# A change to a kernel

A Trainium2 kernel in raw Bass. Each change is traced through the code before it is run; then its result is given, and at the end why.

## The inputs

From the reference program:

~~~python
kernel_name = 'mk_xattn_ffn_d2_seqx_r4_27c215'
~~~

The reference program's inputs, by name, type and shape:

~~~text
x: float32 [16, 256, 256]
ctx_2048: float32 [16, 256, 512]
itok_Bx1_68_817: int32 [16, 1]
mask_BxS2_if0: int32 [16, 256]
L0_xattn_b: float32 [256]
L0_ffn_ln1_w: float32 [256]
L0_ffn_ln1_b: float32 [256]
L0_ffn_ln2_w: float32 [256]
L0_ffn_ln2_b: float32 [256]
L0_ffn_Wqkv: float32 [256, 768]
L0_ffn_bqkv: float32 [768]
L0_ffn_Wo: float32 [256, 256]
L0_ffn_bo: float32 [256]
L0_ffn_gate_W: float32 [256, 8]
L0_ffn_fc1_w: float32 [8, 1024, 256]
L0_ffn_fc1_b: float32 [8, 1024]
L0_ffn_fc2_w: float32 [8, 256, 1024]
L0_ffn_fc2_b: float32 [8, 256]
L1_xattn_W_in: float32 [256, 256]
L1_xattn_b_in: float32 [256]
L1_xattn_g_res: float32 [256]
L1_xattn_g_init: float32 [512]
L1_ffn_kernel: bfloat16 [256, 256]
L1_ffn_input_scale: float32 [1]
L1_ffn_kernel_scale: float32 [1]
L1_ffn_bias: bfloat16 [256]
~~~

## The kernel

This version passes the check below. Parts that the changes do not touch are left out, as marked.

~~~python
import math
from contextlib import ExitStack
import concourse.bass as bass
from concourse import mybir
F32 = mybir.dt.float32
BF16 = mybir.dt.bfloat16
I32 = mybir.dt.int32
U32 = mybir.dt.uint32
ALU = mybir.AluOpType
ACT = mybir.ActivationFunctionType
AX = mybir.AxisListType
P = 128
B, S, D = 16, 256, 256
DC = 512
H, DH = 16, 16
NT = B * S // P
QT = S // P
# ... lines 18 to 38 left out
        self.sem, self.names, self.n = sem, names.split(), len(names.split())
    def at(self, name, b):
        return b * self.n + self.names.index(name) + 1
class Turn:
# ... lines 43 to 45 left out
    def b(self, lag):
        return self.i - lag
    def on(self, lag):
        return self.loop or 0 <= self.i - lag < B
# ... lines 50 to 70 left out
def attention_phase(nc, io, keep, sem):
# ... lines 72 to 75 left out
    res, gap, place, base, cf, cb = (keep[n] for n in ("res", "gap", "place", "base", "cf", "cb"))
    xs = keep["xs"]
    rows, kext, any4, lncol = keep["rows"], keep["kext"], keep["any4"], keep["lncol"]
    with ExitStack() as ctx:
        def sb(name, shape, dt=F32):
            return ctx.enter_context(nc.sbuf_tensor(name, shape, dt))
        ctxb = sb("ctxb", [P, QT, DC])
# ... lines 83 to 117 left out
        tb = [ctx.enter_context(nc.psum_tensor(f"tb{n}", [P, 512], F32)) for n in range(2)]
        s1 = [ctx.enter_context(nc.psum_tensor(f"s1_{n}", [P, 2, S], F32)) for n in range(2)]
        s2 = [ctx.enter_context(nc.psum_tensor(f"s2_{n}", [P, 2, S], F32)) for n in range(2)]
        ob = ctx.enter_context(nc.psum_tensor("ob", [P, 4, S], F32))
# ... lines 122 to 146 left out
        def passed(eng, steps, name, t, lag, back=0):
            if t.ref - lag - back >= 0:
                eng.wait_ge(steps.sem, steps.at(name, t.b(lag) - back))
                if t.loop and (eng is nc.gpsimd or eng is nc.vector and name in ("stats", "stats2")):
                    eng.sem_inc(s_seen[eng.engine], 1)
# ... lines 152 to 173 left out
        def parity(b):
            return bass.ds(b % 2, 1)
        TOK = lambda t, lag: bass.ds(t.b(lag) * QT, QT)
        block = ctx.enter_context(nc.Block())
        n_load = 3
        @block.sync
        def _(sp):
            def load_ctx(t, lag):
                passed(sp, XD0, "stats", t, lag, 1)
                sp.dma_start(res[:, TOK(t, lag), :], io["x"][bass.ds(t.b(lag), 1)].rearrange("o (t p) d -> p (o t) d", p=P)).then_inc(s_x, 16)
                passed(sp, XD0, "klo", t, lag, 1)
                passed(sp, XP1, "v", t, lag, 1)
                sp.dma_start(ctxb[:], io["ctx"][bass.ds(t.b(lag), 1)].rearrange("o (t p) d -> p (o t) d", p=P)).then_inc(s_ctx, 16)
            load_ctx(Turn(0), 0)
            for dst, src in (
                (wqkv[:], io["wqkv"].rearrange("(k p) n -> p k n", p=P)),
                (wo[:], io["wo"].rearrange("(k p) n -> p k n", p=P)),
                (wgate[:], io["wgate"].rearrange("(k p) n -> p k n", p=P)),
            ):
                sp.dma_start(dst, src).then_inc(s_load, 16)
            load_ctx(Turn(1), 0)
            sp.wait_ge(s_set, 2)
            spare = NTILE - TOPK * B * S // SLOTS
            for n in range(spare):
                sp.dma_start(xs[E * REGION + n * SLOTS:E * REGION + (n + 1) * SLOTS, :].rearrange("(s p) d -> p s d", p=P),
                             empty[:].unsqueeze(1).broadcast_to((P, ST, D))).then_inc(s_empty, 16)
            with sp.Fori(2, B) as b:
                load_ctx(Turn(b, 2), 0)
            sp.wait_ge(s_empty, 16 * spare)
        @block.gpsimd
        def _(pool):
# ... lines 205 to 217 left out
            def x_norm(t, lag):
                r = rs["x"]
                passed(pool, XD0, "aggr", t, lag)
                pool.tensor_scalar(r[:, 0, :], mv["x"][:, :, 1], EPS, None, ALU.add).then_inc(XP0.sem, 1)
# ... lines 222 to 224 left out
                pool.tensor_tensor(r[:, 2, :], r[:, 1, :], any4[:, bass.ds(t.b(lag), 1)].broadcast_to((P, QT)), ALU.mult).then_inc(XP0.sem, 1)
# ... lines 226 to 233 left out
            def x_kext(t, lag):
                src = kext[:, bass.ds(t.b(lag), 1), :, :]
                for tt in range(QT):
                    last = pool.tensor_copy(ks["x"][:, tt, :, 48:52], src[:, :, tt, :].broadcast_to((P, H, 4)))
                last.then_inc(XP0.sem, 1)
            def x_v(t, lag):
# ... lines 240 to 242 left out
                pool.tensor_copy(v1["x"][:, :, :, 0:DH],
                                 ctxb[:, :, D:DC].rearrange("p t (h d) -> p t h d", h=H)).then_inc(XP1.sem, 1)
            def x_sum(t, lag):
                t_wait_read(pool, t, "x_back1", lag)
                pool.tensor_tensor(res[:, TOK(t, lag), :], res[:, TOK(t, lag), :], att["x"][:], ALU.add).then_inc(XP1.sem, 1)
            def c_norm(t, lag):
                r, v = rs["c"], mv["c"][:, :, 1]
                passed(pool, CD1, "aggr", t, lag)
                pool.tensor_scalar(r[:, 0, :], v, EPS, None, ALU.add).then_inc(CP1.sem, 1)
# ... lines 252 to 254 left out
                pool.tensor_tensor(r[:, 2, :], r[:, 1, :], r[:, 1, :], ALU.mult).then_inc(CP1.sem, 1)
                passed(pool, CP1, "r1sq", t, lag)
                pool.tensor_tensor(r[:, 3, :], r[:, 2, :], v, ALU.mult).then_inc(CP1.sem, 1)
                passed(pool, CP1, "v2", t, lag)
                pool.tensor_scalar(r[:, 4, :], r[:, 3, :], EPS, None, ALU.add).then_inc(CP1.sem, 1)
# ... lines 260 to 262 left out
                pool.tensor_tensor(r[:, 6, :], r[:, 5, :], r[:, 1, :], ALU.mult).then_inc(CP1.sem, 1)
            def c_norm2(t, lag):
                passed(pool, CD2, "aggr2", t, lag)
                pool.tensor_scalar(rs2[:, 0, :], mv2[:, :, 1], EPS, None, ALU.add).then_inc(CP2.sem, 1)
                passed(pool, CP2, "veps2", t, lag)
                pool.tensor_tensor(rs2[:, 1, :], rs2[:, 0, :], halfneg[:], ALU.pow).then_inc(CP2.sem, 1)
            def c_sum(t, lag):
                t_wait_read(pool, t, "c_wo", lag)
                pool.tensor_tensor(res[:, TOK(t, lag), :], res[:, TOK(t, lag), :], xp[:], ALU.add).then_inc(CP2.sem, 1)
            def r_scatter(t, lag):
                passed(pool, RD, "placeu", t, lag)
                for k in range(TOPK):
                    for tt in range(QT):
                        n = k * QT + tt
                        pool.indirect_dma_start(xs[:, :], bass.IndirectOffsetOnAxis(placeu[:, n:n + 1], 0), xh2[:, tt, :], None)\
                            .then_inc(s_rows, 16)
            def turn(t):
                if t.on(0):
                    x_v(t, 0)
                if t.on(1):
                    c_norm(t, 1)
                if t.on(3):
                    r_scatter(t, 3)
                if t.on(1):
                    split_copies("c", t, 1, "kq")
                if t.on(-1):
# ... lines 289 to 291 left out
                if t.on(2):
                    c_norm2(t, 2)
                    c_sum(t, 2)
                if t.on(0):
# ... lines 296 to 299 left out
        def _(act):
# ... lines 301 to 340 left out
            def c_xt(t, lag):
                t_wait_full(act, t, "c_xt", lag)
                src = tb[bank_of["c_xt"]][:].rearrange("p (k s) -> p k s", k=KD)
                for k in range(KD):
                    last = act.activation(nxt[:, k, :], src[:, k, :], ACT.Identity, scale=lncol[:, 0, k:k + 1], bias=lncol[:, 1, k:k + 1])
# ... lines 346 to 354 left out
            def turn(t):
                x, c1, c2, x_next = t.on(0), t.on(1), t.on(2), t.on(-1)
# ... lines 357 to 393 left out
        def _(v):
            v.wait_ge(s_set, 2)
            def stats(k, t, lag):
# ... lines 397 to 400 left out
                for tt in range(QT):
                    last = v.bn_stats(st[k][:, tt, :], res[:, bass.ds(t.b(lag) * QT + tt, 1), :].rearrange("p o d -> p (o d)"))
# ... lines 403 to 408 left out
            def x_q(t, lag):
                passed(v, XP0, "rq", t, lag)
                passed(v, XA0, "qhi", t, lag, 1)
                for tt in range(QT):
                    last = v.tensor_scalar(qf["x"][:, tt, :], res[:, bass.ds(t.b(lag) * QT + tt, 1), :], mv["x"][:, tt, 0:1],
                                           rs["x"][:, 2, tt:tt + 1], ALU.subtract, ALU.mult)
# ... lines 415 to 446 left out
            def normalize(k, t, lag, tiles):
                for qq in tiles:
# ... lines 449 to 455 left out
                    v.tensor_tensor(att[k][:, qq, :].rearrange("p (h d) -> p h d", h=H), view[:, :, 0:DH],
                                    rden[k][:, qq, :].unsqueeze(2).broadcast_to((P, H, DH)), ALU.mult).then_inc(t_free[bank_of[name]], 1)
# ... lines 458 to 461 left out
            def c_center(t, lag, dst, factor):
                if factor == 6:
                    passed(v, CP1, "r12", t, lag)
                for tt in range(QT):
                    last = v.tensor_scalar(dst[:, :, tt, :], res[:, bass.ds(t.b(lag) * QT + tt, 1), :], mv["c"][:, tt, 0:1],
                                           rs["c"][:, factor, tt:tt + 1], ALU.subtract, ALU.mult)
                last.then_inc(CD1.sem, 1)
            def c_nt(t, lag):
# ... lines 470 to 472 left out
                for k in range(KD):
                    last = v.tensor_scalar(n2[:, k, :], src[:, k, :], lncol[:, 2, k:k + 1], lncol[:, 3, k:k + 1], ALU.mult, ALU.add)
# ... lines 475 to 480 left out
            def c_xp(t, lag):
                t_wait_full(v, t, "c_wo", lag)
                passed(v, CP2, "x2", t, lag, 1)
                v.tensor_tensor(xp[:].rearrange("p t d -> p (t d)").unsqueeze(1), tb[bank_of["c_wo"]][:].unsqueeze(1),
                                xin[:, parity(t.b(lag))].rearrange("p o t d -> p o (t d)"), ALU.add).then_inc(t_free[bank_of["c_wo"]], 1)
# ... lines 486 to 495 left out
            def c_xh2(t, lag):
# ... lines 497 to 499 left out
                for tt in range(QT):
                    last = v.tensor_scalar(xh2[:, tt, :], xp[:, tt, :], mv2[:, tt, 0:1], rs2[:, 1, tt:tt + 1], ALU.subtract, ALU.mult)
                last.then_inc(CD2.sem, 1)
            def r_choose(t, lag, piece):
# ... lines 504 to 520 left out
                if piece == 3:
                    passed(v, RD, "idf", t, lag)
                    v.tensor_tensor(chosen[:].rearrange("p k t e -> p (k t) e"),
                                    cf[:, CF_IOTA:CF_IOTA + E].unsqueeze(1).broadcast_to((P, TOPK * QT, E)),
                                    idf[:].rearrange("p k t -> p (k t)").unsqueeze(2).broadcast_to((P, TOPK * QT, E)), ALU.is_equal).then_inc(RD.sem, 1)
                    passed(v, RD, "chosen", t, lag)
                    v.tensor_tensor(hot[:], chosen[:, 0], chosen[:, 1], ALU.add).then_inc(RD.sem, 1)
            def r_place(t, lag, piece):
                if piece == 0:
# ... lines 530 to 532 left out
                    v.tensor_tensor(rank[:], cnt[:, 0:QT, :], base[:].unsqueeze(1).broadcast_to((P, QT, E)), ALU.add).then_inc(RD.sem, 1)
                    passed(v, RD, "rank", t, lag)
                    v.tensor_tensor(base[:], cnt[:, QT, :], base[:], ALU.add).then_inc(t_free[bank_of["r_cnt"]], 1)
                    for k in range(TOPK):
                        last = v.tensor_tensor(picked[:, k], chosen[:, k], rank[:], ALU.mult)
                    last.then_inc(RD.sem, 1)
                if piece == 1:
                    passed(v, RD, "picked", t, lag)
                    v.tensor_reduce(placef[:], picked[:].rearrange("p k t e -> p (k t) e"), AX.X, ALU.add).then_inc(RD.sem, 1)
                if piece == 2:
# ... lines 543 to 545 left out
                    v.tensor_scalar(placeu[:], placef[:], -1.0, None, ALU.add).then_inc(RD.sem, 1)
                    v.tensor_scalar(place[:, bass.ds(t.b(lag), 1), :], placef[:].unsqueeze(1), -1.0, None, ALU.add).then_inc(RD.sem, 1)
            def turn(t):
                x, c1, c2, r, x_next = t.on(0), t.on(1), t.on(2), t.on(3), t.on(-1)
# ... lines 550 to 559 left out
                for n in range(STEPS):
# ... lines 561 to 564 left out
                    if c1 and n == 4:
                        c_center(t, 1, xh[:].unsqueeze(1), 6)
                    if r and 6 <= n < 9:
                        r_place(t, 3, n - 6)
                    if c1 and n == 10:
                        c_center(t, 1, xin[:, parity(t.b(1))], 1)
# ... lines 571 to 613 left out
        def _(pe):
# ... lines 615 to 757 left out
            def turn(t):
                x, c1, c2 = t.on(0), t.on(1), t.on(2)
# ... lines 760 to 767 left out
                for n in range(STEPS):
# ... lines 769 to 774 left out
                    if t.on(3) and n == 4:
# ... lines 776 to 826 left out
def setup_phase(nc, io, keep, sem):
    cf, cb, rows, res = keep["cf"], keep["cb"], keep["rows"], keep["res"]
    kext, any4, kq, bounds = keep["kext"], keep["any4"], keep["kq"], keep["bounds"]
    with ExitStack() as ctx:
        def sb(name, shape, dt=F32):
            return ctx.enter_context(nc.sbuf_tensor(name, shape, dt))
# ... lines 833 to 844 left out
        ginit = sb("ginit", [P, D])
        ends = ctx.enter_context(nc.psum_tensor("ends", [P, QT, B], F32))
# ... lines 847 to 849 left out
        loads = (
            (cf[:], io["cf"]), (cb[:], io["cb"]),
            (rows_f[:], io["rows"].rearrange("(p n) -> p n", p=P)), (seq_i[:], io["seq"].partition_broadcast(P)),
            (bcol[:], io["b"]),
            (scales[:, 0:1], io["s_in"].partition_broadcast(P)), (scales[:, 1:2], io["s_k"].partition_broadcast(P)),
            (kw[:], io["kern"].rearrange("(k p) n -> p k n", p=P)),
            (len_i[:], io["lens"]),
            (ginit[:], io["ginit"].partition_broadcast(P)),
            (keep["bias"][:], io["bias"].partition_broadcast(P)),
            (keep["lncol"][:], io["lncol"]),
        )
        block = ctx.enter_context(nc.Block())
        @block.sync
        def _(sp):
            for dst, src in loads:
                sp.dma_start(dst, src).then_inc(s_load, 16)
            sp.wait_ge(s_dve, 5)
            for part in range(3):
                sp.dma_start(rows_d[part].rearrange("(p n) -> p n", p=P), rows_m[:, part, :]).then_inc(s_parts, 16)
            sp.wait_ge(s_parts, 48)
            sp.dma_start(rows[:], rows_d[:, :]).then_inc(s_parts, 16)
            sp.wait_ge(s_parts, 64)
# ... lines 872 to 879 left out
        def _(v):
# ... lines 881 to 892 left out
            after(v.tensor_scalar(any4[:], seq_f[:], 0.0, DH ** -0.5, ALU.is_gt, ALU.mult))
# ... lines 894 to 899 left out
            for tt in range(QT):
                after(v.tensor_scalar(msk[:, tt, :], seq_f[:], cf[:, CF_ROW + tt:CF_ROW + tt + 1], NEG_BIG, ALU.is_le, ALU.mult))
                for part in range(3):
                    after(v.tensor_scalar(kext[:, :, tt, part], any_f[:], bpf[:, part, tt:tt + 1], None, ALU.mult))
                after(v.tensor_tensor(kext[:, :, tt, 3], msk[:, tt, :], any_f[:], ALU.mult))
            after(v.tensor_copy(keep["base"][:], cf[:, CF_REG:CF_REG + E]))
            after(v.reciprocal(rscale[:], scales[:]))
            after(v.tensor_copy(keep["r_in"][:], rscale[:, 0:1]))
            after(v.tensor_tensor(keep["s_out"][:], scales[:, 0:1], scales[:, 1:2], ALU.mult))
            after(v.tensor_scalar(kwf[:], kw[:], rscale[:, 1:2], None, ALU.mult))
            after(v.tensor_single_scalar(kexp[:].bitcast(I32), kwf[:].bitcast(I32), 0x7F800000, op=ALU.bitwise_and))
            after(v.tensor_scalar(kbig[:], kexp[:], 2.0 ** -6, C20, ALU.max, ALU.mult))
            after(v.tensor_tensor(ksum[:], kwf[:], kbig[:], ALU.add))
            after(v.tensor_tensor(kq[:], ksum[:], kbig[:], ALU.subtract))
            after(v.tensor_scalar(keep["ginit"][:], ginit[:], math.exp(-PATCH_EPS), None, ALU.mult))
            v.wait_ge(s_ends, 1)
            after(v.tensor_scalar(bounds[:, 0], ends[:], -1.0, None, ALU.add))
            after(v.tensor_scalar(bounds[:, 1], ends[:], -1.0 + S, None, ALU.add))
def expert_phase(nc, io, keep, sem):
    cf, cb, rows, lncol, base, xs, ys = (keep[n] for n in ("cf", "cb", "rows", "lncol", "base", "xs", "ys"))
# ... lines 920 to 924 left out
    with ExitStack() as ctx:
        def sb(name, shape, dt=F32):
            return ctx.enter_context(nc.sbuf_tensor(name, shape, dt))
# ... lines 928 to 945 left out
        pt = ctx.enter_context(nc.psum_tensor("pt", [P, KD, SLOTS], F32))
        hb = [ctx.enter_context(nc.psum_tensor(f"hb{n}", [P, 512], F32)) for n in range(NH)]
        yb = [ctx.enter_context(nc.psum_tensor(f"yb{n}", [P, 512], F32)) for n in range(ST)]
# ... lines 949 to 955 left out
        block = ctx.enter_context(nc.Block())
# ... lines 957 to 968 left out
        def rows_of(a, r, n):
            return a[bass.ds(r, n), :].rearrange("(s p) d -> p s d", p=P)
        def weight_parts(e):
            one, rows_each = bass.ds(e, 1), CHUNK // D
            parts = [(io["fc1"][one, k * P:(k + 1) * P, :].rearrange("o p f -> p (o f)"), [w[:, one, k, :] for w in w1]) for k in range(KD)]
            for n in range(0, FT, rows_each):
                parts.append((io["fc2"][one, n * P:(n + rows_each) * P, :].rearrange("o (k p) d -> p (o k) d", p=P),
# ... lines 976 to 980 left out
        def pad(eng, experts):
            eng.wait_ge(s_zero, 1)
            eng.wait_ge(s_tab, FILLED)
            for e in experts:
                r = eng.value_load(pad_u[0:1, e:e + 1], min_val=e * REGION, max_val=e * REGION + B * S)
                eng.dma_start(rows_of(xs, r, SLOTS), zeros[:].unsqueeze(1).broadcast_to((P, ST, D))).then_inc(s_padded, 16)
        @block.sync
        def _(sp):
            for n, (src, _) in enumerate(weight_parts(0)):
                sp.dma_start(as_part(first[n], n), src).then_inc(s_first[n], 16)
            sp.dma_start(b1[:], io["fc1b"]).then_inc(s_b1, 16)
            pad(sp, range(0, E // 2))
            sp.wait_ge(s_padded, 16 * E)
            sp.wait_ge(s_tab, TABLE)
            def load_x(j, n, h):
                r = sp.value_load(row_u[0:1, bass.ds(j, 1)], min_val=0, max_val=NROWS - SLOTS)
                wait(sp, s_t, j - 1)
                sp.dma_start(xt[n][:], rows_of(xs, r, SLOTS)).then_inc(s_xt[n], 16)
            tiles_loop(sp, load_x)
            for n in range(2):
                sp.wait_ge(s_out[n], 16 * ((NTILE + 1 - n) // 2))
        @block.gpsimd
        def _(pool):
            pool.memset(zeros[:], 0.0).then_inc(s_zero, 1)
            def split_weights(e):
                for n, (src, (high, low)) in enumerate(weight_parts(e)):
                    done = e * (2 * PARTS) + 2 * n
                    got = as_part(wf[:], n).unsqueeze(1)
# ... lines 1009 to 1021 left out
        def _(act):
            act.activation(eg[:], keep["gap"][:], ACT.Exp).then_inc(s_eg, 1)
            pad(act, range(E // 2, E))
            for n, (_, (high, _)) in enumerate(weight_parts(0)):
                act.wait_ge(s_first[n], 16)
                act.activation(high, as_part(first[n], n).unsqueeze(1), ACT.Copy).then_inc(s_high0, 1)
# ... lines 1028 to 1034 left out
            def body(j, n, h):
                e = act.value_load(ex7[0:1, bass.ds(j, 1)], min_val=0, max_val=E - 1)
                for f in range(FT):
                    act.wait_ge(s_h, j * FT + f + 1)
                    wait(act, s_lo, j * FT + f + 1 - NH)
                    act.activation(hf[:, f % NH, :], hb[f % NH][:, 0:SLOTS], ACT.Gelu, bias=b1[:, bass.ds(e * FT + f, 1)]).then_inc(s_gelu, 1)
# ... lines 1041 to 1050 left out
        def _(v):
# ... lines 1052 to 1059 left out
            after(v.tensor_scalar(tiles_i[:], fill[:], float(SLOTS - 1), None, ALU.add))
            after(v.tensor_single_scalar(tiles_i[:], tiles_i[:], SLOTS.bit_length() - 1, op=ALU.arith_shift_right))
            after(v.tensor_copy(tiles[:], tiles_i[:]))
            after(v.tensor_tensor_scan(ends[:], one8[:], tiles[:], 0.0, ALU.mult, ALU.add))
            after(v.tensor_copy(starts[:, 0:1], cf[:, CF_REG:CF_REG + 1]))
            after(v.scalar_tensor_tensor(out=starts[:, 1:E + 1], in0=ends[:], scalar=-float(SLOTS), in1=cf[:, CF_REG + 1:CF_REG + E + 1],
                                         op0=ALU.mult, op1=ALU.add))
            number = cf[0:1, CF_IOTA:CF_IOTA + NTILE]
            after(v.tensor_tensor(ended, number.unsqueeze(2).broadcast_to((1, NTILE, E)),
                                  ends[0:1, :].unsqueeze(1).broadcast_to((1, NTILE, E)), ALU.is_ge))
            after(v.tensor_reduce(ex[:], ended, AX.X, ALU.add))
            after(v.tensor_tensor(is_ex[:], cf[0:1, CF_IOTA:CF_IOTA + E + 1].unsqueeze(1).broadcast_to((1, NTILE, E + 1)),
                                  ex[:].unsqueeze(2).broadcast_to((1, NTILE, E + 1)), ALU.is_equal))
            after(v.tensor_tensor(is_ex[:], is_ex[:], starts[0:1, :].unsqueeze(1).broadcast_to((1, NTILE, E + 1)), ALU.mult))
            after(v.tensor_reduce(row[:], is_ex[:], AX.X, ALU.add))
            after(v.scalar_tensor_tensor(out=row[:], in0=number, scalar=float(SLOTS), in1=row[:], op0=ALU.mult, op1=ALU.add))
# ... lines 1076 to 1078 left out
            for n, (_, (high, low)) in enumerate(weight_parts(0)):
                v.wait_ge(s_high0, n + 1)
                v.wait_ge(s_first[n], 16)
                v.tensor_tensor(low, as_part(first[n], n).unsqueeze(1), high, ALU.subtract).then_inc(s_split, 2)
            def weigh(j):
                v.wait_ge(s_t, j + 1)
                for k in range(KD):
                    last = v.tensor_scalar(nf[:, k, :], pt[:, k, :], lncol[:, 2, k:k + 1], lncol[:, 3, k:k + 1], ALU.mult, ALU.add)
# ... lines 1087 to 1103 left out
            after(v.tensor_scalar(den[:], eg[:], 1.0, None, ALU.add))
            after(v.reciprocal(keep["g1"][:], den[:]))
            after(v.tensor_tensor(keep["g2"][:], eg[:], keep["g1"][:], ALU.mult))
            place = keep["place"][:].rearrange("p b n -> p (b n)")
            after(v.tensor_scalar(shift[:], tiles[:], float(SLOTS), -float(REGION), ALU.mult, ALU.add))
            after(v.tensor_copy(moved, place))
            for e in range(1, E):
                after(v.tensor_scalar(move, place, float(e * REGION), shift[:, e - 1:e], ALU.is_ge, ALU.mult))
                after(v.tensor_tensor(moved, moved, move, ALU.add))
            after(v.tensor_copy(keep["place_y"][:].rearrange("p b n -> p (b n)"), moved))
        @block.tensor
        def _(pe):
            ones3, idf = cb[0:3, CB_ONE:CB_ONE + P], cf[:, CF_ID:CF_ID + P]
            def turn_tile(j, n, h):
                pe.wait_ge(s_xt[n], h * 16 + 16)
                wait(pe, s_nf, j)
                for k in range(KD):
                    for s in range(ST):
                        last = pe.transpose(pt[:, k, s * P:(s + 1) * P], xt[n][:, s, k * P:(k + 1) * P], idf)
                last.then_inc(s_t, 1)
            pe.wait_ge(s_tab, TABLE)
            def body(j, n, h):
                e = pe.value_load(ex7[0:1, bass.ds(j, 1)], min_val=0, max_val=E - 1)
                one = bass.ds(e, 1)
                pe.wait_ge(s_split, (e + 1) * (2 * PARTS))
                pe.sem_inc(s_seen_pe, 1)
                pe.wait_ge(s_nl, j + 1)
                for f in range(FT):
                    wait(pe, s_gelu, j * FT + f + 1 - NH)
                    i = 0
                    for k in range(KD):
                        for wp, xp in ((0, 0), (0, 1), (1, 0)):
                            last = pe.matmul(hb[f % NH][:, 0:SLOTS], w1[wp][:, one, k, f * P:(f + 1) * P].rearrange("p o f -> p (o f)"),
                                             nx[xp][:, k, :], start=i == 0, stop=i == 3 * KD - 1)
                            i += 1
                    last.then_inc(s_h, 1)
                if not isinstance(j, int) or j + 1 < NTILE:
                    turn_tile(j + 1, 1 - n, h + n)
                for k in range(ST):
                    wait(pe, s_yt, (j - 1) * ST + k + 1)
                    out = yb[k][:, 0:D]
                    pe.sem_inc(s_seen_pe, 1)
                    pe.matmul(out, ones3, rows[:, bass.ds(e * D + RW_FC2, D)], start=True, stop=False)
                    for f in range(FT):
                        if k == 0:
                            pe.wait_ge(s_lo, j * FT + f + 1)
                        for hp, wp in ((0, 0), (0, 1), (1, 0)):
                            last = pe.matmul(out, hid[hp][:, f, k * P:(k + 1) * P],
                                             w2[wp][:, one, f, :].rearrange("p o d -> p (o d)"), start=False, stop=f == FT - 1 and hp == 1)
                    last.then_inc(s_y, 1)
            turn_tile(0, 0, 0)
            tiles_loop(pe, body)
def last_phase(nc, io, keep, sem):
    res, cf, cb, rows, bounds, kq, lncol = (keep[n] for n in ("res", "cf", "cb", "rows", "bounds", "kq", "lncol"))
    with ExitStack() as ctx:
        def sb(name, shape, dt=F32):
            return ctx.enter_context(nc.sbuf_tensor(name, shape, dt))
        win = sb("win", [P, KD, D])
        where = sb("where", [P, TOPK * QT], U32)
# ... lines 1163 to 1169 stand in the diff
        bnd, cum, plug = sb("bnd", [P, S]), sb("cum", [P, S]), sb("plug", [P, S])
        take = sb("take", [P, QT, S])
        mt = sb("mt", [P, QT, S])
        sth, mvh, rh = sb("sth", [P, QT, 6]), sb("mvh", [P, QT, 2]), sb("rh", [P, 7, QT])
        xh, nt = sb("xh_c", [P, QT, D]), sb("nt", [P, KD, S])
        x3 = sb("x3", [P, 2, QT, D])
        stq, mvq, rq = sb("stq", [P, QT, 6]), sb("mvq", [P, QT, 2]), sb("rq", [P, 2, QT])
        xb = sb("xb", [P, QT, D], BF16)
        qv, qe, qb, qsum = (sb(n, [P, QT, D]) for n in ("qv", "qe", "qb", "qsum"))
        qq = sb("qq", [P, QT, D], BF16)
        qt = sb("qt", [P, KD, S], BF16)
        y, ybias = sb("y", [P, QT, D], BF16), sb("ybias", [P, QT, D], BF16)
        out = sb("out_t", [P, QT, D])
        p_cnt, p_mt, p_t, p_h, p_q, p_y = (ctx.enter_context(nc.psum_tensor(n, [P, 512], F32)) for n in ("p_cnt", "p_mt", "p_t", "p_h", "p_q", "p_y"))
        s_load, s_cx, s_set, s_out = sem("l_load"), sem("l_ctx"), sem("l_set"), sem("l_out")
        s_seen = {e.engine: sem(f"l_seen_{n}") for e, n in ((nc.gpsimd, "pool"), (nc.vector, "dve"))}
        AD = Steps(sem("a_dve"), "eq bound bnd cum plug take u")
        AP_ = Steps(sem("a_pool"), "ms rms")
        AA = Steps(sem("a_act"), "square mt")
        AE = Steps(sem("a_pe"), "cnt mt")
        SD = Steps(sem("s_dve"), "sum1 sum2 stats aggr")
        HD = Steps(sem("h_dve"), "xh x3")
        HA = Steps(sem("h_act"), "nt")
        GP = Steps(sem("g_pool"), "where")
        s_yg = sem("rows_gathered")
        HP = Steps(sem("s_pool"), "veps r1 r1sq v2 v2eps r2 r12")
        HE = Steps(sem("h_pe"), "t h")
        QD = Steps(sem("q_dve"), "stats aggr xb exp big sum q bias")
        QP = Steps(sem("q_pool"), "veps rstd out")
        QA = Steps(sem("q_act"), "v qt y")
        QE = Steps(sem("q_pe"), "t y")
        def passed(eng, steps, name, t, lag, back=0):
            if t.ref - lag - back >= 0:
                eng.wait_ge(steps.sem, steps.at(name, t.b(lag) - back))
                if t.loop and (eng is nc.gpsimd or eng is nc.vector and name in ("stats", "sum2", "xh")):
                    eng.sem_inc(s_seen[eng.engine], 1)
        def parity(b):
            return bass.ds(b % 2, 1)
        block = ctx.enter_context(nc.Block())
        @block.sync
        def _(sp):
# ... lines 1211 to 1218 stand in the diff
            run_turns(sp, turn, lambda t: None)
            sp.wait_ge(s_out, 16 * B)
        @block.gpsimd
        def _(pool):
            pool.memset(halfneg[:], -0.5)
            pool.memset(ones[:], 1.0).then_inc(s_set, 1)
            pool.wait_ge(s_set, 1)
            def gather(t, lag):
                if t.ref - lag >= 1:
                    pool.wait_ge(s_yg, t.b(lag) * (16 * TOPK * QT))
                    pool.sem_inc(s_seen[pool.engine], 1)
                pool.tensor_copy(where[:].unsqueeze(1), keep["place_y"][:, bass.ds(t.b(lag), 1), :]).then_inc(GP.sem, 1)
                passed(pool, GP, "where", t, lag)
                passed(pool, SD, "sum2", t, lag, 1)
                for k in range(TOPK):
                    for tt in range(QT):
                        n = k * QT + tt
                        pool.indirect_dma_start(yg[:, k, tt, :], None, keep["ys"][:, :], bass.IndirectOffsetOnAxis(where[:, n:n + 1], 0))\
                            .then_inc(s_yg, 16)
            def turn(t):
                if t.on(3):
                    passed(pool, QD, "bias", t, 3)
                    if t.ref - 3 >= 1:
                        pool.wait_ge(s_out, t.b(3) * 16)
                    pool.tensor_tensor(out[:].unsqueeze(1), x3[:, parity(t.b(3))], ybias[:].unsqueeze(1), ALU.add).then_inc(QP.sem, 1)
                if t.on(2):
                    passed(pool, QD, "aggr", t, 2)
# ... lines 1246 to 1258 stand in the diff
                    pool.tensor_scalar(rh[:, 0, :], v, EPS, None, ALU.add).then_inc(HP.sem, 1)
                    passed(pool, HP, "veps", t, 0)
                    pool.tensor_tensor(rh[:, 1, :], rh[:, 0, :], halfneg[:], ALU.pow).then_inc(HP.sem, 1)
                    passed(pool, HP, "r1", t, 0)
                    pool.tensor_tensor(rh[:, 2, :], rh[:, 1, :], rh[:, 1, :], ALU.mult).then_inc(HP.sem, 1)
                    passed(pool, HP, "r1sq", t, 0)
                    pool.tensor_tensor(rh[:, 3, :], rh[:, 2, :], v, ALU.mult).then_inc(HP.sem, 1)
                    passed(pool, HP, "v2", t, 0)
                    pool.tensor_scalar(rh[:, 4, :], rh[:, 3, :], EPS, None, ALU.add).then_inc(HP.sem, 1)
                    passed(pool, HP, "v2eps", t, 0)
                    pool.tensor_tensor(rh[:, 5, :], rh[:, 4, :], halfneg[:], ALU.pow).then_inc(HP.sem, 1)
                    passed(pool, HP, "r2", t, 0)
                    passed(pool, HD, "xh", t, 1)
                    pool.tensor_tensor(rh[:, 6, :], rh[:, 5, :], rh[:, 1, :], ALU.mult).then_inc(HP.sem, 1)
            run_turns(pool, turn, lambda t: gather(t, 0))
# ... lines 1274 to 1279 stand in the diff
                    passed(act, HE, "h", t, 1, 1)
# ... lines 1281 to 1292 stand in the diff
                if t.on(2):
                    passed(act, QE, "t", t, 2)
                    act.activation(qt[:].rearrange("p k s -> p (k s)"), p_q[:].bitcast(BF16)[:, 0:2 * S], ACT.Copy).then_inc(QA.sem, 1)
                if t.on(0):
                    passed(act, AE, "mt", t, 0)
                    passed(act, HE, "h", t, 0, 1)
                    act.activation(mt[:].rearrange("p t s -> p (t s)"), p_mt[:], ACT.Copy).then_inc(AA.sem, 1)
                if t.on(2):
                    passed(act, QE, "y", t, 2)
                    passed(act, QD, "bias", t, 2, 1)
                    act.activation(y[:].rearrange("p t d -> p (t d)"), p_y[:], ACT.Copy, scale=keep["s_out"][:, 0:1]).then_inc(QA.sem, 1)
            run_turns(act, turn, lambda t: None)
        @block.vector
        def _(v):
# ... lines 1307 to 1316 stand in the diff
                    passed(v, HE, "t", t, 1, 1)
                    for tt in range(QT):
                        last = v.tensor_scalar(xh[:, tt, :].unsqueeze(1), tok[tt], mvh[:, tt, 0:1], rh[:, 6, tt:tt + 1], ALU.subtract, ALU.mult)
                    last.then_inc(HD.sem, 1)
                if a:
                    iota = cf[:, CF_IOTA:CF_IOTA + S]
                    where = lambda side, tt: bounds[:, side, tt, bass.ds(t.b(0), 1)]
                    passed(v, AE, "cnt", t, 0, 1)
# ... lines 1325 to 1330 stand in the diff
                    for tt in range(QT):
                        last = v.bn_stats(stq[:, tt, :], x3q[:, :, tt, :].rearrange("p o d -> p (o d)"))
                    last.then_inc(QD.sem, 1)
                if a:
                    passed(v, AD, "eq", t, 0)
                    for tt in range(QT):
                        last = v.scalar_tensor_tensor(out=bnd_in[:, tt, :], in0=iota, scalar=where(1, tt), in1=eq[:, tt, :],
                                                      op0=ALU.is_equal, op1=ALU.add)
                    last.then_inc(AD.sem, 1)
                if q:
                    passed(v, QD, "stats", t, 2)
                    for tt in range(QT):
                        last = v.bn_aggr(mvq[:, tt, :], stq[:, tt, :])
                    last.then_inc(QD.sem, 1)
                if a:
                    here = [res[:, bass.ds(t.b(0) * QT + tt, 1), :] for tt in range(QT)]
                    def add_rows(k, g):
                        for tt in range(QT):
                            last = v.scalar_tensor_tensor(out=here[tt], in0=yg[:, k, tt, :].unsqueeze(1), scalar=g[:, bass.ds(t.b(0) * QT + tt, 1)],
                                                          in1=here[tt], op0=ALU.mult, op1=ALU.add)
                        last.then_inc(SD.sem, 1)
                    v.wait_ge(s_yg, (t.b(0) + 1) * (16 * TOPK * QT))
                    add_rows(0, keep["g1"])
                    passed(v, AE, "cnt", t, 0)
                    v.tensor_scalar(bnd[:], p_cnt[:, 0:S], 1.0, None, ALU.min).then_inc(AD.sem, 1)
                    passed(v, SD, "sum1", t, 0)
                    add_rows(1, keep["g2"])
                    passed(v, AD, "bnd", t, 0)
                    v.tensor_tensor_scan(cum[:], ones[:], bnd[:], 0.0, ALU.mult, ALU.add).then_inc(AD.sem, 1)
                    passed(v, SD, "sum2", t, 0)
                    for tt in range(QT):
                        last = v.bn_stats(sth[:, tt, :], here[tt].rearrange("p o d -> p (o d)"))
                    last.then_inc(SD.sem, 1)
                    passed(v, AD, "cum", t, 0)
                    v.tensor_scalar(plug[:], cum[:], -1.0, 0.0, ALU.add, ALU.max).then_inc(AD.sem, 1)
                if q:
                    passed(v, QP, "rstd", t, 2)
                    for tt in range(QT):
                        last = v.tensor_scalar(xb[:, tt, :].unsqueeze(1), x3q[:, :, tt, :], mvq[:, tt, 0:1], rq[:, 1, tt:tt + 1], ALU.subtract, ALU.mult)
                    last.then_inc(QD.sem, 1)
                if a:
                    passed(v, SD, "stats", t, 0)
                    passed(v, HD, "xh", t, 1)
                    for tt in range(QT):
                        last = v.bn_aggr(mvh[:, tt, :], sth[:, tt, :])
                    last.then_inc(SD.sem, 1)
                    passed(v, AD, "plug", t, 0)
                    passed(v, AE, "mt", t, 0, 1)
# ... lines 1379 to 1384 stand in the diff
                    passed(v, QD, "exp", t, 2)
                    v.tensor_scalar(qb[:], qe[:], 2.0 ** -6, C20, ALU.max, ALU.mult).then_inc(QD.sem, 1)
                    passed(v, QD, "big", t, 2)
                    v.tensor_tensor(qsum[:], qv[:], qb[:], ALU.add).then_inc(QD.sem, 1)
# ... lines 1389 to 1401 stand in the diff
                    v.tensor_tensor(x3[:, parity(t.b(1))].rearrange("p o t d -> p o (t d)"),
                                    p_h[:].unsqueeze(1),
                                    res[:, bass.ds(t.b(1) * QT, QT), :].rearrange("p t d -> p (t d)").unsqueeze(1), ALU.add).then_inc(HD.sem, 1)
            run_turns(v, turn, lambda t: None)
        @block.tensor
        def _(pe):
            idb, idf = cb[:, CB_ID:CB_ID + P], cf[:, CF_ID:CF_ID + P]
            ones3, onesb = cb[0:3, CB_ONE:CB_ONE + P], cb[:, CB_ONE:CB_ONE + P]
            pe.wait_ge(s_load, 16)
            def turn(t):
                a, h, q = t.on(0), t.on(1), t.on(2)
                if h:
                    passed(pe, HD, "xh", t, 1)
                    passed(pe, HA, "nt", t, 1, 1)
                    for k in range(KD):
                        for tt in range(QT):
                            last = pe.transpose(p_t[:, k * S + tt * P:k * S + (tt + 1) * P], xh[:, tt, k * P:(k + 1) * P], idf)
                    last.then_inc(HE.sem, 1)
                if a:
                    passed(pe, AD, "bound", t, 0)
                    passed(pe, AD, "bnd", t, 0, 1)
                    for tt in range(QT):
                        last = pe.matmul(p_cnt[:, 0:S], onesb, bnd_in[:, tt, :], start=tt == 0, stop=tt == QT - 1)
                    last.then_inc(AE.sem, 1)
                if h:
                    passed(pe, HA, "nt", t, 1)
                    passed(pe, AA, "mt", t, 1)
                    passed(pe, AD, "u", t, 1)
                    passed(pe, HD, "x3", t, 1, 1)
                    half = parity(t.b(1))
                    for tt in range(QT):
                        o = p_h[:, tt * D:(tt + 1) * D]
                        ts_ = slice(tt * P, (tt + 1) * P)
                        pe.matmul(o, ones3, rows[:, RW_IN:RW_IN + D], start=True, stop=False)
                        for k in range(KD):
                            pe.matmul(o, nt[:, k, ts_], win[:, k, :], start=False, stop=False)
                        for k in range(QT):
                            last = pe.matmul(o, mt[:, k, ts_], u[:, half, k, :].rearrange("p o d -> p (o d)"),
                                             start=False, stop=k == QT - 1)
                    last.then_inc(HE.sem, 1)
                if q:
                    passed(pe, QD, "q", t, 2)
                    passed(pe, QA, "qt", t, 2, 1)
                    pq = p_q[:].bitcast(BF16)
                    for k in range(KD):
# ... lines 1447 to 1449 left out
                if a:
                    passed(pe, AD, "take", t, 0)
                    passed(pe, AA, "mt", t, 0, 1)
# ... lines 1453 to 1456 left out
                if q:
                    passed(pe, QA, "qt", t, 2)
                    passed(pe, QA, "y", t, 2, 1)
# ... lines 1460 to 1464 left out
def build(nc, io):
    with ExitStack() as ctx:
        def sb(name, shape, dt=F32):
            return ctx.enter_context(nc.sbuf_tensor(name, shape, dt))
        def sem(name):
            return ctx.enter_context(nc.semaphore(name))
        keep = {
# ... lines 1472 to 1474 left out
            "xs": nc.dram_tensor("xs", (NROWS, D), F32, kind="Internal").ap(),
            "ys": nc.dram_tensor("ys", (NTILE * SLOTS, D), F32, kind="Internal").ap(),
# ... lines 1477 to 1479 left out
            "bias": sb("bias", [P, D], BF16), "lncol": sb("lncol", [P, 5, KD]),
            "r_in": sb("r_in", [P, 1]), "s_out": sb("s_out", [P, 1]), "ginit": sb("ginit_s", [P, D]),
        }
        setup_phase(nc, io, keep, sem)
        attention_phase(nc, io, keep, sem)
        expert_phase(nc, io, keep, sem)
        last_phase(nc, io, keep, sem)
# ... lines 1487 to 1508 left out
def kernel(**inputs):
# ... lines 1510 to 1515 left out
    data = {
        "cf": cf, "cb": cb, "x": a["x"], "ctx": a["ctx_2048"], "seq": a["itok_Bx1_68_817"].reshape(-1),
# ... lines 1518 to 1521 left out
        "win": a["L1_xattn_W_in"].T, "ginit": a["L1_xattn_g_init"][0:D],
        "kern": a["L1_ffn_kernel"], "s_in": a["L1_ffn_input_scale"], "s_k": a["L1_ffn_kernel_scale"], "bias": a["L1_ffn_bias"],
# ... lines 1524 to 1526 left out
    io = {k: nc.dram_tensor(f"in_{k}", v.shape, mybir.dt.from_np(v.dtype), kind="ExternalInput").ap() for k, v in data.items()}
    io["out"] = nc.dram_tensor("out", (B, S, D), F32, kind="ExternalOutput").ap()
    build(nc, io)
    r = run(nc, [{f"in_{k}": v for k, v in data.items()}], core_ids=[0])
    return r.results[0]["out"]
~~~

## The check

Each version is built for the chip and then run in the instruction-level simulator with its race detector on. The run must end, and the outputs must be finite and agree with the reference within bounds. A version can fail by a data race, a semaphore race, a deadlock, NaN or inf, wrong values, a read of memory that it has not written, or a refusal by the build. The simulator fills memory that was never written with NaN and refuses most reads of bytes that still belong to an earlier tile.

## Change 1, to the kernel above

~~~diff
--- before.py
+++ after.py
@@ -1163,7 +1163,7 @@
         yg = sb("yg", [P, TOPK, QT, D])
         ones = sb("ones", [P, S])
         halfneg = sb("halfneg_c", [P, QT])
-        cx, junk = sb("cx", [P, QT, DC]), sb("junk", [P, QT, DC])
+        cx, junk = sb("cx", [P, 2, QT, DC]), sb("junk", [P, QT, DC])
         ss, ra = sb("ss", [P, QT]), sb("ra", [P, 2, QT])
         u = sb("u", [P, 2, QT, D])
         eq, bnd_in = sb("eq", [P, QT, S]), sb("bnd_in", [P, QT, S], BF16)
@@ -1211,8 +1211,9 @@
             sp.dma_start(win[:], io["win"].rearrange("(k p) n -> p k n", p=P)).then_inc(s_load, 16)
             def turn(t):
                 if t.on(0):
-                    passed(sp, AD, "u", t, 0, 1)
-                    sp.dma_start(cx[:], io["ctx"][bass.ds(t.b(0), 1)].rearrange("o (t p) d -> p (o t) d", p=P)).then_inc(s_cx, 16)
+                    passed(sp, AD, "u", t, 0, 2)
+                    passed(sp, AA, "square", t, 0, 1)
+                    sp.dma_start(cx[:, parity(t.b(0))], io["ctx"][bass.ds(t.b(0), 1)].rearrange("o (t p) d -> p o t d", p=P)).then_inc(s_cx, 16)
                 if t.on(3):
                     passed(sp, QP, "out", t, 3)
                     sp.dma_start(io["out"][bass.ds(t.b(3), 1)].rearrange("o (t p) d -> p (o t) d", p=P), out[:]).then_inc(s_out, 16)
@@ -1246,13 +1247,13 @@
                     pool.tensor_scalar(rq[:, 0, :], mvq[:, :, 1], EPS, None, ALU.add).then_inc(QP.sem, 1)
                     passed(pool, QP, "veps", t, 2)
                     pool.tensor_tensor(rq[:, 1, :], rq[:, 0, :], halfneg[:], ALU.pow).then_inc(QP.sem, 1)
-                if t.on(-1):
-                    gather(t, -1)
                 if t.on(0):
                     passed(pool, AA, "square", t, 0)
                     pool.tensor_scalar(ra[:, 0, :], ss[:], 1.0 / DC, EPS, ALU.mult, ALU.add).then_inc(AP_.sem, 1)
                     passed(pool, AP_, "ms", t, 0)
                     pool.tensor_tensor(ra[:, 1, :], ra[:, 0, :], halfneg[:], ALU.pow).then_inc(AP_.sem, 1)
+                if t.on(-1):
+                    gather(t, -1)
                 if t.on(0):
                     v = mvh[:, :, 1]
                     passed(pool, SD, "aggr", t, 0)
@@ -1274,6 +1275,12 @@
         @block.scalar
         def _(act):
             def turn(t):
+                if t.on(0):
+                    act.wait_ge(s_cx, (t.b(0) + 1) * 16)
+                    passed(act, AP_, "ms", t, 0, 1)
+                    for tt in range(QT):
+                        last = act.activation(junk[:, tt, :].unsqueeze(1), cx[:, parity(t.b(0)), tt, :], ACT.Square, accum_out=ss[:, tt:tt + 1])
+                    last.then_inc(AA.sem, 1)
                 if t.on(1):
                     passed(act, HE, "t", t, 1)
                     pt = p_t[:].rearrange("p (k s) -> p k s", k=KD)
@@ -1281,12 +1288,6 @@
                     for k in range(KD):
                         last = act.activation(nt[:, k, :], pt[:, k, :], ACT.Copy, scale=lncol[:, 4, k:k + 1])
                     last.then_inc(HA.sem, 1)
-                if t.on(0):
-                    act.wait_ge(s_cx, (t.b(0) + 1) * 16)
-                    passed(act, AP_, "ms", t, 0, 1)
-                    for tt in range(QT):
-                        last = act.activation(junk[:, tt, :], cx[:, tt, :], ACT.Square, accum_out=ss[:, tt:tt + 1])
-                    last.then_inc(AA.sem, 1)
                 if t.on(2):
                     passed(act, QD, "xb", t, 2)
                     act.activation(qv[:], xb[:], ACT.Copy, scale=keep["r_in"][:, 0:1]).then_inc(QA.sem, 1)
@@ -1307,10 +1308,6 @@
             v.wait_ge(s_set, 1)
             def turn(t):
                 a, h, q = t.on(0), t.on(1), t.on(2)
-                if t.on(3):
-                    passed(v, QA, "y", t, 3)
-                    passed(v, QP, "out", t, 3, 1)
-                    v.tensor_tensor(ybias[:], y[:], keep["bias"][:].unsqueeze(1).broadcast_to((P, QT, D)), ALU.add).then_inc(QD.sem, 1)
                 if h:
                     tok = [res[:, bass.ds(t.b(1) * QT + tt, 1), :] for tt in range(QT)]
                     passed(v, HP, "r12", t, 1)
@@ -1325,6 +1322,10 @@
                     for tt in range(QT):
                         last = v.tensor_scalar(eq[:, tt, :], iota, where(0, tt), None, ALU.is_equal)
                     last.then_inc(AD.sem, 1)
+                if t.on(3):
+                    passed(v, QA, "y", t, 3)
+                    passed(v, QP, "out", t, 3, 1)
+                    v.tensor_tensor(ybias[:], y[:], keep["bias"][:].unsqueeze(1).broadcast_to((P, QT, D)), ALU.add).then_inc(QD.sem, 1)
                 if q:
                     x3q = x3[:, parity(t.b(2))]
                     passed(v, HD, "x3", t, 2)
@@ -1379,6 +1380,13 @@
                     for tt in range(QT):
                         last = v.tensor_scalar(take[:, tt, :], plug[:], cf[:, CF_ROW + tt:CF_ROW + tt + 1], None, ALU.is_equal)
                     last.then_inc(AD.sem, 1)
+                if a:
+                    passed(v, AP_, "rms", t, 0)
+                    passed(v, HE, "h", t, 0, 2)
+                    for tt in range(QT):
+                        last = v.scalar_tensor_tensor(out=u[:, parity(t.b(0)), tt, :].rearrange("p o d -> p (o d)"), in0=cx[:, parity(t.b(0)), tt, 0:D].rearrange("p o d -> p (o d)"),
+                                                      scalar=ra[:, 1, tt:tt + 1], in1=keep["ginit"][:], op0=ALU.mult, op1=ALU.mult)
+                    last.then_inc(AD.sem, 1)
                 if q:
                     passed(v, QA, "v", t, 2)
                     v.tensor_single_scalar(qe[:].bitcast(I32), qv[:].bitcast(I32), 0x7F800000, op=ALU.bitwise_and).then_inc(QD.sem, 1)
@@ -1389,13 +1397,6 @@
                     passed(v, QD, "sum", t, 2)
                     passed(v, QE, "t", t, 2, 1)
                     v.tensor_tensor(qq[:], qsum[:], qb[:], ALU.subtract).then_inc(QD.sem, 1)
-                if a:
-                    passed(v, AP_, "rms", t, 0)
-                    passed(v, HE, "h", t, 0, 2)
-                    for tt in range(QT):
-                        last = v.scalar_tensor_tensor(out=u[:, parity(t.b(0)), tt, :].rearrange("p o d -> p (o d)"), in0=cx[:, tt, 0:D],
-                                                      scalar=ra[:, 1, tt:tt + 1], in1=keep["ginit"][:], op0=ALU.mult, op1=ALU.mult)
-                    last.then_inc(AD.sem, 1)
                 if h:
                     passed(v, HE, "h", t, 1)
                     passed(v, QP, "out", t, 1, 2)
~~~

### Trace

1. The hunks in order.
- `cx` becomes [P,2,QT,DC], 4096 B per partition more. `junk` is unchanged.
- SP load: the `AD "u"` wait goes from back 1 to back 2, an `AA "square"` back 1 wait is added, and the destination is the parity half.
- Pool: `gather(t, -1)` moves behind the `ms`/`rms` pair, which writes `ra`.
- Act: the square block moves from behind `nt` to the head of the turn and reads the parity half.
- Vector: `bias` moves behind `eq`; `u` moves from behind `q` to behind `take` and reads the parity half.

2. Shapes. The load target is [P,1,2,512] and its source "p o t d" is [128,1,2,512]. Square reads [P,1,512] and writes `junk[:, tt, :].unsqueeze(1)`, also [P,1,512]. The `u` input is flattened to [P,256], matching `ginit`. All operands are in SBUF, legal for ScalarE and VectorE. The full space total cannot be formed from the printed lines, and the growth is 4 KiB.

3. Do the step counts still match increment order? AD per turn gives eq, bound, bnd, cum, plug, take, u, with u still seventh. QD in turn b gives bias(b-3), value 8(b-3)+8, then stats(b-2), value 8(b-2)+1: monotone. AA gives square then mt. AP_ gives ms then rms. The names still match their numbers.

4. Can two loads share `s_cx` in flight? Load b waits for square(b-1), and act reached that only after `act.wait_ge(s_cx, (t.b(0) + 1) * 16)`, i.e. 16b. Load 1 therefore starts at a settled 16, load 2 at 32, load 15 at 240. The full-count rule for DMA semaphores is kept.

5. Is a `cx` half overwritten early? Load 2 reuses half 0. Its readers are square(0), covered by square(1) on act, and u(0), covered by `AD "u"` back 2 (value 7). Load 3 waits for u(1), value 14, and load 15 for u(13), value 98. Those waits close it.

6. Can the moved gather block anything? Gather(b+1) waits for sum2(b). Vector reaches sum2(b) through `s_yg` of b and cnt(b), before its rms wait, and pool needs only square(b) before the gather. For u(b), h(b-2) comes from PE turn b-1. Bias(b-3) needs y(b-3) from act turn b-1 and out(b-4) from pool turn b-1. No cycle appears.

7. The SP wait on u(b-1) has been removed. What else did it protect? Pool writes `ra[:, 1, :]` in the pow of `rms`, and vector reads `ra[:, 1, tt:tt + 1]` in u. The old chain was u(b-1), load b, square(b), ms(b), rms(b). The new chain starts from u(b-2). Does some other wait hold rms(b) behind u(b-1)?

8. Middle trip, b=5: pool begins with `passed(pool, QD, "bias", t, 3)`, bias(2), issued by vector in turn 5 after u(4). VectorE is strict FIFO, so u(4) is finished by then. Trip 15 is the same with bias(12). At b=2 there is no bias wait, but `passed(pool, QD, "aggr", t, 2)` is aggr(0) in vector turn 2, after u(1). Both are closed.

9. First crossing, b=1. `t.on(3)` and `t.on(2)` are false, so pool turn 1 opens with square(1). Gather(1) ran in pool turn 0 and waited for sum2(0), before u(0) on vector. Pool turn 0 also waited for aggr(0), likewise before u(0). Load 1 has no u wait, since ref-2 is -1, and waits only for square(0). Act turn 1 now begins with square(1), waiting for `s_cx` 32 and ms(0). The previous act work is mt(0), held by PE mt(0), which waits for take(0), the step directly before u(0). The old position behind `nt`(0) would also have ordered it: `HE "t"` follows xh(0) in vector turn 1, after u(0). That is gone too.

10. Take(0) therefore releases PE mt(0), act mt(0), square(1), pool ms(1) and pow(1), while vector runs u(0) with no edge to pow(1). Pow(1) writes `ra[:, 1, :]` against u(0)'s scalar reads: the same bytes on two engines. A late result would scale u(0) by batch 1's rms, but the missing order exists whichever is faster. The body of `run_turns` is left out; the printed turns show no barrier.

11. The other buffers keep guards. `ss` has the ms(b-1) wait. `u` has h(b-2). `ybias` has out(b-4), and `y` is rewritten only after bias(b-3). `where` has the `s_yg` wait.

12. Ranking: the only fault found is the unordered write of `ra[:, 1]` by pool rms(1) against vector u(0), present on the first crossing. The forecast is a data race reported by the detector. The remaining doubt lies in the unprinted turn driver.

Verdict before the run: it fails with a data race (chance of passing: 10 in 100).

### Result

The version failed with a data race.

~~~text
RaceCondition: Single-core race (core 0)
WRITE(ra) without proper synchronization with prior op READ(ra) which is DVE instruction #2419, but this WRITE is only synchronized with DVE instructions through #2418.
Prior Instruction I-11126 : DVE TensorScalarPtr wait:S[a_pool]>=2 out=[dt.float32@u_set:[[1024, 128], [1, 256]]] in=[dt.float32@cx_set:[[2048, 128], [1, 256]], dt.float32@ra_set+2:[[4, 128], [1, 1]], dt.float32@ginit_s_set:[[256, 128], [1, 256]]] op0=AluOpType.mult reverse0=False op1=AluOpType.mult reverse1=False apply_transpose=False is_tensor_scalar_addr=False is_scalar_tensor_tensor=True is_tensor_tensor_scan=False negate_second_output=False 
Current Instruction I-10644 :  PL TensorTensor wait:S[a_pool]>=3 out=[dt.float32@ra_set+2:[[4, 128], [1, 2]]] in=[dt.float32@ra_set:[[4, 128], [1, 2]], dt.float32@halfneg_c_set:[[2, 128], [1, 2]]] op=AluOpType.pow  update:S[a_pool]++1
~~~

## Why change 1 failed

Another version passed the same check. Against the failing version:

~~~diff
--- before.py
+++ after.py
@@ -1251,6 +1251,7 @@
                     passed(pool, AA, "square", t, 0)
                     pool.tensor_scalar(ra[:, 0, :], ss[:], 1.0 / DC, EPS, ALU.mult, ALU.add).then_inc(AP_.sem, 1)
                     passed(pool, AP_, "ms", t, 0)
+                    passed(pool, AD, "u", t, 0, 1)
                     pool.tensor_tensor(ra[:, 1, :], ra[:, 0, :], halfneg[:], ALU.pow).then_inc(AP_.sem, 1)
                 if t.on(-1):
                     gather(t, -1)
~~~

The fault is a write-after-read race on `ra`. In pool turn 1 the pow `pool.tensor_tensor(ra[:, 1, :], ra[:, 0, :], halfneg[:], ALU.pow)` writes what u(0) reads on Vector as `scalar=ra[:, 1, tt:tt + 1]`. The message gives the trips. `a_pool` counts ms, rms per batch, so the read's wait of 2 is rms(0) and the write's wait of 3 is ms(1). `ra_set+2` with one element is the tt=0 read.

Before the change, load 1 waited on `passed(sp, AD, "u", t, 0, 1)`, and square(1) also stood behind `nt`(0). Both orders followed u(0). The change relaxed the first to back 2, skipped at trip 1, and moved the square to the head of act's turn. What remains is take(0), PE mt(0), act mt(0), square(1), ms(1), pow(1). That chain matches DVE being known only through #2418, likely the last take, with u(0) first at #2419.

The repair `passed(pool, AD, "u", t, 0, 1)` waits for `AD` at 7 when b=1, the end of u(0). It adds a real order, so it cures the race.

The rule is in the code's semaphores and the message. The Trainium skill's architecture overview calls unsynced concurrent access a real hazard, so a chip is exposed too. The long chain makes an actual overwrite unlikely (not run); it would give u(0) batch 1's scale.

The trace in hindsight. The forecast was right, for the real cause. Step 7 asked what the removed u(b-1) wait had protected, and steps 9 and 10 decided the case by finding take(0) as the last Vector step ordered before pow(1). Recounted: u(0) is 7, u(13) is 98, load 15 starts at 240, bias is 8(b-3)+8, and `a_pool` 2 and 3 are rms(0) and ms(1). No step's conclusion is false. Step 6 is loosely worded where it says that pool needs only square(b) before the gather: once later stages are on, pool also waits for bias(b-3), an earlier output store and aggr(b-2). Those waits stood before the gather in the old code too, so its finding of no cycle is not affected. The result settles the doubt about `run_turns`: no unprinted barrier orders turn 0 before turn 1 here. The pass of the repaired version agrees with steps 5 and 11, which found the other buffers guarded. It does not test step 8, which is about `ra` on later trips, because the repair waits for u(b-1) there as well.

To carry over. When double buffering one buffer relaxes a wait from back 1 to back 2, list every single-buffered value that the old wait ordered indirectly, such as `ra`. Trace the first crossing, where waits of later pipeline stages are still off.
